# A change to a kernel

A Trainium2 kernel in Tile for eight cores. Each change is traced through the code before it is run; then its result is given, and at the end why.

## The inputs

From the reference program:

~~~python
kernel_name = 'mk_perceiver_d1_seqx_r8_101271'
~~~

The reference program's inputs, by name, type and shape, before any split over the cores:

~~~text
x: bfloat16 [2, 128, 256]
ctx_2048: bfloat16 [2, 2048, 256]
L0_xattn_Wq: bfloat16 [256, 256]
L0_xattn_Wk: bfloat16 [256, 256]
L0_xattn_Wv: bfloat16 [256, 256]
L0_attn_W_qkv: bfloat16 [256, 768]
L0_attn_b_qkv: bfloat16 [768]
L0_attn_W_out: bfloat16 [256, 256]
L0_attn_b_out: bfloat16 [256]
L0_ffn_gate_w: bfloat16 [64, 256]
L0_ffn_w_gate_up: bfloat16 [64, 352, 256]
L0_ffn_w_down: bfloat16 [64, 256, 176]
L0_ffn_ws_gate_up: bfloat16 [704, 256]
L0_ffn_ws_down: bfloat16 [256, 352]
~~~

## The kernel

This version passes the check below.

~~~python
import concourse.bass as bass
from concourse import mybir
from concourse.bass import MemoryType
from concourse.masks import make_identity
from contextlib import ExitStack
BF = mybir.dt.bfloat16
F32 = mybir.dt.float32
ACT = mybir.ActivationFunctionType
ALU = mybir.AluOpType
AX = mybir.AxisListType
ET = mybir.EngineType
HG = ("core_b", "hbm")
ALL8 = ("core_a", "core_b", "hbm")
def input_shard_spec():
    return {
        "x": ("core_a", None, None),
        "ctx_2048": ("core_a", None, None),
        "L0_xattn_Wk": (HG, None),
        "L0_xattn_Wv": (HG, None),
        "L0_attn_W_qkv": (None, HG),
        "L0_attn_b_qkv": (HG,),
        "L0_ffn_w_gate_up": (ALL8, None, None),
        "L0_ffn_w_down": (ALL8, None, None),
        "L0_ffn_ws_down": (None, ALL8),
    }
def bc(ap, axis, n):
    ap = ap.unsqueeze(axis)
    shape = list(ap.shape)
    shape[axis] = n
    return ap.to_broadcast(shape)
def kernel(tc, ins, outs):
    with ExitStack() as es:
        _kernel(tc, ins, outs, es)
def _kernel(tc, ins, outs, es):
    nc = tc.nc
    full = lambda h: h[tuple(slice(None) for _ in h.shape)]
    ins = {n: full(h) for n, h in ins.items()}
    out = full(outs[0])
    x_d, ctx_d = ins["x"], ins["ctx_2048"]
    groups = [list(range(8))]
    cst = es.enter_context(tc.tile_pool(name="cst", bufs=1))
    wrk = es.enter_context(tc.tile_pool(name="wrk", bufs=2))
    region = tc.manual_schedule(engines={ET.PE, ET.Activation, ET.DVE, ET.SP, ET.Pool})
    region.__enter__()
    xs = cst.tile([128, 256], BF, name="xs")
    wkv = cst.tile([128, 256], BF, name="wkv")
    wq = cst.tile([128, 2, 256], BF, name="wq")
    ctx = cst.tile([128, 16, 256], BF, name="ctx")
    starts, chunks = [0, 2, 4, 8, 12], [2, 2, 4, 4, 4]
    def load_ctx(c):
        s, n = starts[c], chunks[c]
        nc.sync.dma_start(
            out=ctx[:, s : s + n, :],
            in_=ctx_d[0, s * 128 : (s + n) * 128, :].rearrange("(p n) d -> p n d", n=n),
        )
    nc.scalar.dma_start(out=wq[:], in_=ins["L0_xattn_Wq"].rearrange("(o p) d -> p o d", p=128))
    nc.scalar.preload_act_table_set("natural_log_exp_and_others")
    nc.sync.dma_start(out=xs[:], in_=x_d[0])
    nc.sync.dma_start(out=wkv[0:64, :], in_=ins["L0_xattn_Wk"])
    nc.sync.dma_start(out=wkv[64:128, :], in_=ins["L0_xattn_Wv"])
    for c in range(5):
        load_ctx(c)
    ps = es.enter_context(tc.tile_pool(name="ps", bufs=1, space=MemoryType.PSUM))
    cnt = [0, 0, 0]
    def bk(b, shape, dt=F32):
        cnt[0] += 1
        return ps.tile(shape, dt, name=f"b{b}_{cnt[0]}", offset=2048 * b, bufs=1)
    def ps_s():
        cnt[1] += 1
        return bk(2 * (cnt[1] % 2), [128, 2, 512])
    def ps_tr(shape, dt=BF):
        cnt[2] += 1
        return bk(4 + cnt[2] % 2, shape, dt)
    def ps_pj(shape):
        return bk(6, shape)
    ones = cst.tile([128, 128], BF, name="ones")
    nc.vector.memset(ones[:], 1.0)
    eps5 = cst.tile([128, 1], F32, name="eps5")
    nc.vector.memset(eps5[:], 1e-5)
    eps6 = cst.tile([128, 1], F32, name="eps6")
    nc.vector.memset(eps6[:], 1e-6)
    pid = nc.vector.partition_id()
    grp = pid % 4
    bat = pid // 4
    idf = cst.tile([128, 128], F32, name="idf")
    make_identity(nc, idf[:])
    idb = cst.tile([128, 128], BF, name="idb")
    nc.vector.tensor_copy(idb[:], idf[:])
    acc = bk(7, [128, 2, 128])
    def warm(n):
        for _ in range(n):
            nc.tensor.matmul(
                acc[:, 0, :], lhsT=ones[:], rhs=ones[:], start=True, stop=True, skip_group_check=True
            )
    warm(26)
    wgu_d = ins["L0_ffn_w_gate_up"]
    gu = cst.tile([128, 2, 11, 256], BF, name="gu")
    wd = cst.tile([128, 2, 8, 176], BF, name="wd")
    wqkv = cst.tile([128, 2, 192], BF, name="wqkv")
    wout = cst.tile([64, 4, 256], BF, name="wout")
    boutb = cst.tile([128, 256], BF, name="boutb")
    brow = cst.tile([1, 192], BF, name="brow")
    gw = cst.tile([64, 256], BF, name="gw")
    sgu = cst.tile([44, 2, 256], BF, name="sgu")
    sd = cst.tile([128, 2, 44], BF, name="sd")
    nc.sync.dma_start(out=wqkv[:], in_=ins["L0_attn_W_qkv"].rearrange("(k p) n -> p k n", p=128))
    nc.sync.dma_start(out=brow[:], in_=ins["L0_attn_b_qkv"].unsqueeze(0))
    for s in range(2):
        nc.sync.dma_start(
            out=gu[:, s], in_=wgu_d[:, s * 176 : (s + 1) * 176, :].rearrange("e (j i) d -> e j i d", i=11)
        )
    nc.sync.dma_start(out=wout[:], in_=ins["L0_attn_W_out"].rearrange("(g p) n -> p g n", p=64))
    nc.sync.dma_start(out=boutb[:], in_=ins["L0_attn_b_out"].partition_broadcast(128))
    nc.sync.dma_start(out=gw[:], in_=ins["L0_ffn_gate_w"])
    for hh in range(2):
        nc.sync.dma_start(
            out=wd[:, hh], in_=ins["L0_ffn_w_down"][:, hh * 128 : (hh + 1) * 128, :].rearrange("e p f -> p e f")
        )
    wsg = ins["L0_ffn_ws_gate_up"].rearrange("(s f) d -> f s d", s=2)
    nc.sync.dma_start(out=sgu[:], in_=wsg[bass.ds(nc.sync.partition_id() * 44, 44), :, :])
    nc.sync.dma_start(out=sd[:], in_=ins["L0_ffn_ws_down"].rearrange("(k p) f -> p k f", p=128))
    vaug = cst.tile([128, 16, 8, 32], BF, name="vaug")
    for v in range(4):
        nc.gpsimd.memset(vaug[:, 4 * v : 4 * v + 4], 0.0)
        nc.gpsimd.memset(vaug[:, 4 * v : 4 * v + 4, :, 8:9], 1.0)
    vs = cst.tile([128, 4, 17], BF, name="vs")
    mpad = cst.tile([128, 4, 32], BF, name="mpad")
    wqk = cst.tile([128, 2, 2, 4, 32], BF, name="wqk")
    bpad = cst.tile([1, 2, 4, 32], BF, name="bpad")
    st1 = wrk.tile([128, 6], F32, name="st1")
    mv1 = wrk.tile([128, 2], F32, name="mv1")
    nc.vector.bn_stats(st1[:], xs[:])
    nc.vector.bn_aggr(mv1[:], st1[:])
    xc = wrk.tile([128, 256], BF, name="xc")
    nc.vector.tensor_scalar(xc[:], xs[:], mv1[:, 0:1], None, op0=ALU.subtract)
    epsq = wrk.tile([128, 1], F32, name="epsq")
    nc.vector.tensor_scalar(epsq[:], mv1[:, 1:2], 1e-5, 1e-6, op0=ALU.add, op1=ALU.mult)
    qmask = cst.tile([128, 4], F32, name="qmask")
    selx = cst.tile([128, 16], BF, name="selx")
    nc.vector.tensor_copy(selx[:], idb[:, bass.ds(pid * 16, 16)])
    nc.vector.tensor_reduce(
        qmask[:], idf[:].rearrange("p (c h d) -> p h c d", c=4, h=4), axis=AX.XY, op=ALU.add
    )
    def cp(eng, o, i):
        nc.vector.tensor_copy(o, i) if eng == "v" else nc.scalar.copy(o, i)
    kT = cst.tile([128, 8, 128], BF, name="kT")
    U = [dict() for _ in range(5)]
    def stepA(u, eng="v"):
        s, n = starts[u], chunks[u]
        ptr = ps_tr([128, n, 2, 128])
        for t in range(n):
            for k in range(2):
                nc.tensor.transpose(ptr[:, t, k, :], ctx[:, s + t, k * 128 : (k + 1) * 128], idb[:])
        cT = wrk.tile([128, 4, 2, 128], BF, name="cT")
        nc.vector.tensor_copy(cT[:, 0:n], ptr[:])
        U[u]["cT"] = cT
    def stepB(u, pk):
        n, cT = chunks[u], U[u]["cT"]
        for t in range(n):
            for k in range(2):
                nc.tensor.matmul(pk[:, t, :], lhsT=cT[:, t, k, :], rhs=wkvT[:, k, :], start=(k == 0), stop=(k == 1))
        U[u]["pk"] = pk
    def kview(t, n, s):
        return t.rearrange("p n (h d s) -> p (n h) d s", h=8, s=2)[:, :, :, s]
    def stepB2(u):
        n = chunks[u]
        kv = wrk.tile([128, 4, 128], BF, name="kv")
        nc.vector.tensor_copy(kv[:, 0:n], U[u]["pk"][:, 0:n])
        U[u]["kv"] = kv
    def stepC(u):
        s, n = starts[u], chunks[u]
        kv = U[u]["kv"][:, 0:n]
        ksq = wrk.tile([128, 32, 8], F32, name="ksq")
        nc.gpsimd.tensor_tensor(ksq[:, 0 : 8 * n], kview(kv, n, 0), kview(kv, n, 0), op=ALU.mult)
        nc.gpsimd.tensor_copy(vaug[:, s : s + n, :, 0:8].rearrange("p n h d -> p (n h) d"), kview(kv, n, 1))
        U[u]["ksq"] = ksq
    def stepD(u):
        n = chunks[u]
        ssk = wrk.tile([128, 32], F32, name="ssk")
        nc.vector.tensor_reduce(ssk[:, 0 : 8 * n], U[u]["ksq"][:, 0 : 8 * n], axis=AX.X, op=ALU.add)
        U[u]["ssk"] = ssk
    def stepE(u):
        m = 8 * chunks[u]
        lnk = wrk.tile([128, 32], F32, name="lnk")
        nc.scalar.activation(lnk[:, 0:m], U[u]["ssk"][:, 0:m], ACT.Ln, bias=eps6[:], scale=0.125)
        rk = wrk.tile([128, 32], F32, name="rk")
        nc.scalar.activation(rk[:, 0:m], lnk[:, 0:m], ACT.Exp, scale=-0.5)
        U[u]["rk"] = rk
    def stepF(u, src):
        m = 8 * chunks[u]
        kh = wrk.tile([128, 32, 8], BF, name="kh")
        nc.vector.tensor_tensor(kh[:, 0:m], src, bc(U[u]["rk"][:, 0:m], 2, 8), op=ALU.mult)
        U[u]["kh"] = kh
    def stepG(u):
        s, n = starts[u], chunks[u]
        pkt = ps_tr([128, n // 2, 128])
        khf = U[u]["kh"][:].rearrange("p a d -> p (a d)")
        for t in range(n // 2):
            nc.tensor.transpose(pkt[:, t, :], khf[:, t * 128 : (t + 1) * 128], idb[:])
        nc.vector.tensor_copy(kT[:, s // 2 : (s + n) // 2, :], pkt[:])
    pxc = bk(1, [128, 2, 128], BF)
    for k in range(2):
        nc.tensor.transpose(pxc[:, k, :], xc[:, k * 128 : (k + 1) * 128], idb[:])
    xcT = cst.tile([128, 2, 128], BF, name="xcT")
    nc.vector.tensor_copy(xcT[:], pxc[:])
    warm(3)
    wqT = cst.tile([128, 2, 2, 32], BF, name="wqT")
    pwq = [bk(0, [128, 2, 128], BF), bk(3, [128, 2, 128], BF)]
    for k in range(2):
        for o in range(2):
            nc.tensor.transpose(pwq[k][:, o, :], wq[:, o, k * 128 : (k + 1) * 128], idb[:])
        nc.vector.tensor_copy(wqT[:, k], pwq[k][:, :, bass.ds(grp * 32, 32)])
    wkvT = cst.tile([128, 2, 128], BF, name="wkvT")
    p = bk(4, [128, 2, 128], BF)
    for k in range(2):
        nc.tensor.transpose(p[:, k, :], wkv[:, k * 128 : (k + 1) * 128], idb[:])
    nc.scalar.copy(wkvT[:], p[:])
    pq = bk(1, [128, 64])
    for k in range(2):
        nc.tensor.matmul(
            pq[:], lhsT=xcT[:, k, :], rhs=wqT[:, k].rearrange("p o c -> p (o c)"), start=(k == 0), stop=(k == 1)
        )
    sq = wrk.tile([128, 64], F32, name="sq")
    nc.scalar.activation(sq[:], pq[:], ACT.Square)
    ssq = wrk.tile([128, 8], F32, name="ssq")
    nc.vector.tensor_reduce(ssq[:], sq[:].rearrange("p (h d) -> p h d", d=8), axis=AX.X, op=ALU.add)
    warm(2)
    stepA(0)
    lnq = wrk.tile([128, 8], F32, name="lnq")
    nc.scalar.activation(lnq[:], ssq[:], ACT.Ln, bias=epsq[:], scale=0.125)
    rq = wrk.tile([128, 8], F32, name="rq")
    nc.scalar.activation(rq[:], lnq[:], ACT.Exp, scale=-0.5)
    warm(4)
    pk0 = bk(2, [128, 2, 128])
    stepB(0, pk0)
    qh = wrk.tile([128, 2, 8, 8], BF, name="qh")
    for c in range(2):
        nc.vector.tensor_tensor(qh[:, c], pq[:].rearrange("p (h d) -> p h d", d=8), bc(rq[:], 2, 8), op=ALU.mult)
    stepA(1)
    ksq0 = wrk.tile([128, 32, 8], F32, name="ksq")
    nc.scalar.activation(ksq0[:, 0:16], kview(pk0[:], 2, 0), ACT.Square)
    U[0]["ksq"] = ksq0
    stepD(0)
    pqT = [bk(0, [128, 128], BF), bk(3, [128, 128], BF)]
    for c in range(2):
        nc.tensor.transpose(pqT[c][:], qh[:].rearrange("p c h d -> p (c h d)"), idb[:])
    warm(3)
    stepE(0)
    pk1 = bk(4, [128, 2, 128])
    stepB(1, pk1)
    qbd = cst.tile([128, 4, 128], BF, name="qbd")
    qbdf = qbd[:].rearrange("p h q -> p (h q)")
    for h in range(4):
        if h % 2 == 0:
            nc.vector.tensor_scalar(qbd[:, h, :], pqT[0][:], qmask[:, h : h + 1], None, op0=ALU.mult)
        else:
            nc.scalar.mul(qbd[:, h, :], pqT[1][:], qmask[:, h : h + 1])
    stepF(0, kview(pk0[:], 2, 0))
    ksq1 = wrk.tile([128, 32, 8], F32, name="ksq")
    nc.scalar.activation(ksq1[:, 0:16], kview(pk1[:], 2, 0), ACT.Square)
    U[1]["ksq"] = ksq1
    warm(4)
    pkt0 = bk(1, [128, 128], BF)
    nc.tensor.transpose(pkt0[:], U[0]["kh"][:].rearrange("p a d -> p (a d)")[:, 0:128], idb[:])
    nc.vector.tensor_copy(kT[:, 0, :], pkt0[:])
    stepD(1)
    nc.scalar.copy(vaug[:, 0:2, :, 0:8].rearrange("p n h d -> p (n h) d"), kview(pk0[:], 2, 1))
    stepE(1)
    nc.scalar.copy(vaug[:, 2:4, :, 0:8].rearrange("p n h d -> p (n h) d"), kview(pk1[:], 2, 1))
    stepA(2)
    stepF(1, kview(pk1[:], 2, 0))
    sps, pts = {}, {}
    def S(t):
        sp = ps_s()
        for j in range(2):
            r = 64 * (t % 2) + 32 * j
            nc.tensor.matmul(
                sp[:, j, :], lhsT=kT[r : r + 32, t // 2, :], rhs=qbdf[r : r + 32, :], start=True, stop=True,
                tile_position=(r, 0),
            )
        sps[t] = sp
    def E(t):
        pt = wrk.tile([128, 2, 4, 128], BF, name="p", bufs=3)
        nc.scalar.activation(pt[:].rearrange("p j h q -> p j (h q)"), sps[t][:], ACT.Exp, scale=float(8 ** -0.5))
        pts[t] = pt
    def PV(t):
        for j in range(2):
            for h in range(4):
                nc.tensor.matmul(
                    acc[32 * h : 32 * h + 32, j, :], lhsT=vaug[:, t, 4 * j + h, :], rhs=pts[t][:, j, h, :],
                    start=(t == 0 and j == 0), stop=(t == 15), tile_position=(0, 32 * h), skip_group_check=True,
                )
    guT = cst.tile([128, 2, 2, 11, 128], BF, name="guT")
    wdT = cst.tile([128, 12, 256], BF, name="wdT")
    sguT = cst.tile([128, 2, 2, 44], BF, name="sguT")
    gwT = cst.tile([128, 2, 64], BF, name="gwT")
    wdf = wd[:].rearrange("p h e f -> p h (e f)")
    def trG(s, i0, n, eng):
        p = ps_tr([128, 2, 4, 128])
        for k in range(2):
            for i in range(n):
                nc.tensor.transpose(p[:, k, i, :], gu[:, s, i0 + i, k * 128 : (k + 1) * 128], idb[:])
        cp(eng, guT[:, s, :, i0 : i0 + n, :], p[:, :, 0:n, :])
    def trD(i0, n, eng):
        p = ps_tr([128, 4, 2, 128])
        for i in range(n):
            for k in range(2):
                nc.tensor.transpose(p[:, i, k, :], wdf[:, k, i0 + i :: 11], idb[:])
        cp(eng, wdT[:, i0 : i0 + n, :].rearrange("p i (k h) -> p i k h", k=2), p[:, 0:n, :, :])
    def trS(eng):
        p = ps_tr([128, 2, 2, 44])
        for s in range(2):
            for k in range(2):
                nc.tensor.transpose(p[:, s, k, :], sgu[:, s, k * 128 : (k + 1) * 128], idb[0:44, 0:44])
        cp(eng, sguT[:], p[:])
        p = ps_tr([44, 2, 128])
        for k in range(2):
            nc.tensor.transpose(p[:, k, :], sd[:, k, :], idb[:])
        cp(eng, wdT[0:44, 11, :].rearrange("p (k h) -> p k h", k=2), p[:])
        p = ps_tr([128, 2, 64])
        for k in range(2):
            nc.tensor.transpose(p[:, k, :], gw[:, k * 128 : (k + 1) * 128], idb[0:64, 0:64])
        cp(eng, gwT[:], p[:])
    def prep(u, step):
        if step == "A":
            stepA(u)
        elif step == "B":
            pk = ps_pj([128, chunks[u], 128])
            stepB(u, pk)
        elif step == "B2":
            stepB2(u)
            stepC(u)
        elif step == "D":
            stepD(u)
        elif step == "E":
            stepE(u)
        elif step == "F":
            stepF(u, kview(U[u]["kv"][:, 0 : chunks[u]], chunks[u], 0))
        elif step == "G":
            stepG(u)
    x1 = cst.tile([128, 8, 64], BF, name="x1")
    def stepAh(u, h):
        s = starts[u] + 2 * h
        ptr = ps_tr([128, 2, 2, 128])
        for t in range(2):
            for k in range(2):
                nc.tensor.transpose(ptr[:, t, k, :], ctx[:, s + t, k * 128 : (k + 1) * 128], idb[:])
        if h == 0:
            U[u]["cT"] = wrk.tile([128, 4, 2, 128], BF, name="cT")
        nc.vector.tensor_copy(U[u]["cT"][:, 2 * h : 2 * h + 2], ptr[:])
    def stepBh(u, h):
        if h == 0:
            U[u]["pk"] = bk(6, [128, 4, 128])
        pk, cT = U[u]["pk"], U[u]["cT"]
        for t in (2 * h, 2 * h + 1):
            for k in range(2):
                nc.tensor.matmul(pk[:, t, :], lhsT=cT[:, t, k, :], rhs=wkvT[:, k, :], start=(k == 0), stop=(k == 1))
    def stepV(u, eng):
        s, n = starts[u], chunks[u]
        eng.tensor_copy(
            vaug[:, s : s + n, :, 0:8].rearrange("p n h d -> p (n h) d"), kview(U[u]["kv"][:, 0:n], n, 1)
        )
    def stepC2(u):
        n = chunks[u]
        ksq = wrk.tile([128, 32, 8], F32, name="ksq")
        k_ = kview(U[u]["kv"][:, 0:n], n, 0)
        nc.vector.tensor_tensor(ksq[:, 0 : 8 * n], k_, k_, op=ALU.mult)
        U[u]["ksq"] = ksq
        stepV(u, nc.gpsimd)
    gq = []
    for s_ in range(2):
        for i in range(11):
            gq.append((s_, i))
    def trW(n, eng="v"):
        blks = [gq.pop(0) for _ in range(n)]
        p = ps_tr([128, n, 2, 128])
        for a, (s, i) in enumerate(blks):
            for k in range(2):
                nc.tensor.transpose(p[:, a, k, :], gu[:, s, i, k * 128 : (k + 1) * 128], idb[:])
        if all(b[0] == blks[0][0] for b in blks):
            s, i = blks[0]
            cp(eng, guT[:, s, :, i : i + n, :].rearrange("p k i c -> p i k c"), p[:])
        else:
            for a, (s, i) in enumerate(blks):
                cp(eng, guT[:, s, :, i, :], p[:, a])
    U[2]["pk"] = bk(6, [128, 4, 128])
    S(0)
    warm(8)
    S(1)
    stepB(2, U[2]["pk"])
    stepG(1)
    region.__exit__(None, None, None)
    es.enter_context(tc.manual_schedule(engines={ET.PE, ET.Activation, ET.DVE, ET.SP}))
    def sq2():
        ksq = wrk.tile([128, 32, 8], F32, name="ksq")
        nc.scalar.activation(ksq[:], kview(U[2]["pk"][:], 4, 0), ACT.Square)
        U[2]["ksq"] = ksq
        stepD(2)
        nc.vector.tensor_copy(
            vaug[:, 4:8, :, 0:8].rearrange("p n h d -> p (n h) d"), kview(U[2]["pk"][:], 4, 1)
        )
    def slotF(u):
        stepF(u, kview(U[u]["kv"][:], 4, 0))
    pre = {2: 2, 6: 3, 10: 4}
    post = {
        0: lambda: (sq2(), stepAh(3, 0)),
        1: lambda: (stepE(2), stepF(2, kview(U[2]["pk"][:], 4, 0)), stepAh(3, 1)),
        2: lambda: (stepBh(3, 0), stepBh(3, 1), stepB2(3), stepC(3)),
        3: lambda: trW(2),
        4: lambda: (stepAh(4, 0), stepD(3)),
        5: lambda: (stepE(3), slotF(3), stepAh(4, 1)),
        6: lambda: (stepBh(4, 0), stepBh(4, 1), stepB2(4), stepC(4)),
        7: lambda: trW(2),
        8: lambda: (trW(2), stepD(4)),
        9: lambda: (stepE(4), slotF(4), trW(2)),
    }
    for t in range(16):
        E(t)
        if t in pre:
            stepG(pre[t])
        if t + 2 < 16:
            S(t + 2)
        PV(t)
        post.get(t, lambda: trW(2))()
        if t == 10:
            cc1_ctx = tc.collective(replica_groups=groups, shared_outs=[x1[:]], sems=1)
            cc1 = cc1_ctx.__enter__()
            nc.gpsimd.memset(vs[:], 1.0)
            nc.gpsimd.memset(mpad[:], 0.0)
            nc.gpsimd.memset(bpad[:], 0.0)
            w4 = wqkv[:].rearrange("p k (h c) -> p k h c", c=48)
            for s in range(2):
                for k in range(2):
                    nc.gpsimd.tensor_copy(wqk[:, s, k], w4[:, k, :, 16 * s : 16 * s + 32])
            for s in range(2):
                nc.gpsimd.tensor_copy(
                    bpad[:, s, :, 0:16], brow[:].rearrange("p (h c) -> p h c", c=48)[:, :, 16 * s : 16 * s + 16]
                )
    accs = wrk.tile([128, 2, 128], F32, name="accs")
    nc.scalar.copy(accs[:, 0, :], acc[:, 0, :])
    nc.vector.tensor_copy(accs[:, 1, :], acc[:, 1, :])
    po = ps_pj([128, 2, 4, 32])
    for j in range(2):
        nc.tensor.transpose(po[:, j].rearrange("p h d -> p (h d)"), accs[:, j, :], idf[:])
    rden = wrk.tile([128, 2, 4], F32, name="rden")
    nc.vector.reciprocal(rden[:], po[:, :, :, 8])
    o1 = wrk.tile([128, 2, 4, 8], F32, name="o1")
    nc.vector.tensor_tensor(
        o1[:].rearrange("p j h d -> p (j h) d"), po[:, :, :, 0:8].rearrange("p j h d -> p (j h) d"),
        bc(rden[:].rearrange("p j h -> p (j h)"), 2, 8), op=ALU.mult,
    )
    mine = wrk.tile([128, 2, 32], BF, name="mine")
    nc.vector.tensor_tensor(
        mine[:], o1[:].rearrange("p j h d -> p j (h d)"),
        xs[:].rearrange("p (j c) -> p j c", j=2)[:, :, bass.ds(grp * 32, 32)], op=ALU.add,
    )
    (recv,) = cc1.sems
    inc = cc1.remote_dma_broadcast_einops(
        x1[:], mine[:].rearrange("p j c -> p (j c)"), remote_sem=recv, repeat="R p f -> S p R f"
    )
    cc1.wait_inc(recv, inc, acquire=[x1[:]])
    cc1_ctx.__exit__(None, None, None)
    selr = cst.tile([128, 16], BF, name="selr")
    with nc.allow_low_precision(reason="0/1 mask"):
        nc.vector.tensor_reduce(selr[:], idf[:].rearrange("p (r a) -> p a r", r=8), axis=AX.X, op=ALU.add)
    esel = cst.tile([8, 128], BF, name="esel")
    nc.vector.tensor_copy(esel[:].rearrange("e (f j) -> e f j", j=16), bc(idf[0:8, 0:8], 2, 16))
    while gq:
        trW(min(4, len(gq)))
    trD(0, 4, "v")
    trS("s")
    pb = ps_pj([128, 2])
    for s in range(2):
        nc.tensor.matmul(
            pb[:, s : s + 1], lhsT=bpad[:, s].rearrange("p h c -> p (h c)"), rhs=ones[0:1, 0:1], start=True, stop=True
        )
    bqkv = cst.tile([128, 2], F32, name="bqkv")
    nc.vector.tensor_copy(bqkv[:], pb[:])
    at = cst.tile([64, 8, 128], BF, name="at")
    cc2_ctx = tc.collective(replica_groups=groups, shared_outs=[at[:]], sems=1)
    cc2 = cc2_ctx.__enter__()
    def rstd_of(var, name):
        ln = wrk.tile([128, 1], F32, name="ln_" + name)
        nc.scalar.activation(ln[:], var, ACT.Ln, bias=eps5[:])
        r = wrk.tile([128, 1], F32, name="r_" + name)
        nc.scalar.activation(r[:], ln[:], ACT.Exp, scale=-0.5)
        return r
    x1o = x1[:, bass.ds(bat * 4, 4), :]
    st2 = wrk.tile([128, 6], F32, name="st2")
    nc.vector.bn_stats(st2[:], x1o)
    mv2 = wrk.tile([128, 2], F32, name="mv2")
    nc.vector.bn_aggr(mv2[:], st2[:])
    r2 = rstd_of(mv2[:, 1:2], "2")
    x1b = cst.tile([128, 2, 2, 4, 32], F32, name="x1b")
    for b in range(2):
        nc.gpsimd.tensor_tensor(
            x1b[:, b].rearrange("p j g c -> p g j c"), x1[:, 4 * b : 4 * b + 4, :].rearrange("p g (j c) -> p g j c", j=2),
            boutb[:].rearrange("p (j g c) -> p g j c", j=2, g=4), op=ALU.add,
        )
    xn = wrk.tile([128, 2, 4, 32], BF, name="xn")
    nc.vector.tensor_scalar(
        xn[:].rearrange("p j g c -> p g j c"), x1o.rearrange("p g (j c) -> p g j c", j=2),
        mv2[:, 0:1], r2[:], op0=ALU.subtract, op1=ALU.mult,
    )
    xnf = xn[:].rearrange("p j g c -> p (j g c)")
    p = ps_tr([128, 2, 128])
    for k in range(2):
        nc.tensor.transpose(p[:, k, :], xnf[:, k * 128 : (k + 1) * 128], idb[:])
    xnT = wrk.tile([128, 2, 128], BF, name="xnT")
    nc.vector.tensor_copy(xnT[:], p[:])
    pqs = ps_tr([128, 128], F32)
    pks = ps_tr([128, 128], F32)
    pvs = ps_pj([128, 64])
    for k in range(2):
        nc.tensor.matmul(pqs[:], lhsT=wqk[:, 0, k].rearrange("p h c -> p (h c)"), rhs=xnT[:, k, :], start=(k == 0), stop=(k == 1))
    for k in range(2):
        nc.tensor.matmul(pks[:], lhsT=wqk[:, 1, k].rearrange("p h c -> p (h c)"), rhs=xnT[:, k, :], start=(k == 0), stop=(k == 1))
    w4 = wqkv[:].rearrange("p k (h c) -> p k h c", c=48)
    b4 = brow[:].rearrange("p (h c) -> p h c", c=48)
    nc.tensor.matmul(pvs[:], lhsT=ones[0:1, 0:128], rhs=b4[:, :, 32:48], start=True, stop=False)
    for k in range(2):
        nc.tensor.matmul(pvs[:], lhsT=xnT[:, k, :], rhs=w4[:, k, :, 32:48], start=False, stop=(k == 1))
    qsT = wrk.tile([128, 128], BF, name="qsT")
    nc.vector.tensor_scalar(qsT[:], pqs[:], bqkv[:, 0:1], None, op0=ALU.add)
    ksT = wrk.tile([128, 128], BF, name="ksT")
    nc.scalar.activation(ksT[:], pks[:], ACT.Identity, bias=bqkv[:, 1:2])
    nc.scalar.copy(vs[:, :, 0:16], pvs[:].rearrange("p (h d) -> p h d", d=16))
    for hp in range(2):
        s = ps_s()
        for u in range(2):
            r = 32 * (2 * hp + u)
            nc.tensor.matmul(s[:, u, 0:128], lhsT=qsT[r : r + 16, :], rhs=ksT[r : r + 16, :], start=True, stop=True, tile_position=(r, 0))
        nc.vector.tensor_reduce(mpad[:, 2 * hp : 2 * hp + 2, 0:1], s[:, :, 0:128], axis=AX.X, op=ALU.max, negate=True)
    pm = ps_tr([128, 128])
    nc.tensor.transpose(pm[:], mpad[:].rearrange("p h c -> p (h c)"), idb[:])
    mT = wrk.tile([128, 128], BF, name="mT")
    nc.vector.tensor_copy(mT[:], pm[:])
    ss = []
    for hp in range(2):
        s = ps_s()
        ss.append(s)
        for u in range(2):
            r = 32 * (2 * hp + u)
            nc.tensor.matmul(s[:, u, 0:128], lhsT=ksT[r : r + 16, :], rhs=qsT[r : r + 16, :], start=True, stop=False, tile_position=(r, 0))
    pt = wrk.tile([128, 4, 128], BF, name="pt")
    for hp in range(2):
        for u in range(2):
            r = 32 * (2 * hp + u)
            nc.tensor.matmul(ss[hp][:, u, 0:128], lhsT=ones[r : r + 1, 0:128], rhs=mT[r : r + 1, :], start=False, stop=True, tile_position=(r, 0))
        nc.scalar.activation(pt[:, 2 * hp : 2 * hp + 2, :], ss[hp][:, :, 0:128], ACT.Exp, scale=0.25)
    pa = ps_pj([128, 4, 17])
    for h in range(4):
        nc.tensor.matmul(pa[:, h, :], lhsT=pt[:, h, :], rhs=vs[:, h, :], start=True, stop=True)
    rs = wrk.tile([128, 4], F32, name="rs")
    nc.vector.reciprocal(rs[:], pa[:, :, 16])
    ao = wrk.tile([128, 4, 16], BF, name="ao")
    nc.vector.tensor_tensor(ao[:], pa[:, :, 0:16], bc(rs[:], 2, 16), op=ALU.mult)
    pao = ps_tr([64, 128])
    nc.tensor.transpose(pao[:], ao[:].rearrange("p h d -> p (h d)"), idb[:])
    mine2 = wrk.tile([64, 128], BF, name="mine2")
    nc.vector.tensor_copy(mine2[:], pao[:])
    (recv,) = cc2.sems
    inc = cc2.remote_dma_broadcast_einops(at[:], mine2[:], remote_sem=recv, repeat="R p f -> S p R f")
    cc2.wait_inc(recv, inc, acquire=[at[:]])
    cc2_ctx.__exit__(None, None, None)
    trD(4, 4, "v")
    trD(8, 3, "v")
    rv = cst.tile([128, 512], BF, name="rv")
    cc3_ctx = tc.collective(replica_groups=groups, shared_outs=[rv[:]], sems=1)
    cc3 = cc3_ctx.__enter__()
    def ps_gu():
        cnt[1] += 1
        return bk(2 * (cnt[1] % 3), [128, 2, 512])
    def ps_ms(shape, dt=F32):
        return bk(6, shape, dt)
    y = bk(7, [128, 2, 256])
    x2 = cst.tile([128, 2, 256], F32, name="x2")
    xT = cst.tile([128, 2, 256], BF, name="xT")
    mv3 = cst.tile([128, 2, 2], F32, name="mv3")
    xn3 = cst.tile([128, 2, 256], BF, name="xn3")
    px = ps_gu()
    for b in range(2):
        for g in range(4):
            nc.tensor.matmul(px[:, b, 0:256], lhsT=at[:, 4 * b + g, :], rhs=wout[:, g, :], start=(g == 0), stop=(g == 3))
    r3 = []
    for b in range(2):
        nc.vector.tensor_tensor(
            x2[:, b, :], px[:, b, 0:256], x1b[:, b].rearrange("p j g c -> p (j g c)"), op=ALU.add
        )
        st3 = wrk.tile([128, 6], F32, name="st3")
        nc.vector.bn_stats(st3[:], x2[:, b, :])
        nc.vector.bn_aggr(mv3[:, b, :], st3[:])
        r3.append(rstd_of(mv3[:, b, 1:2], "3"))
    for b in range(2):
        nc.vector.tensor_scalar(
            xn3[:, b, :], x2[:, b, :], mv3[:, b, 0:1], r3[b][:], op0=ALU.subtract, op1=ALU.mult
        )
    pxt = ps_gu()[:].rearrange("p a c -> p (a c)").bitcast(BF).rearrange("p (b k t) -> p b k t", b=2, k=8)
    for b in range(2):
        for k in range(2):
            nc.tensor.transpose(pxt[:, b, k, :], xn3[:, b, k * 128 : (k + 1) * 128], idb[:])
        cp("vs"[b], xT[:, :, b * 128 : (b + 1) * 128], pxt[:, b, 0:2])
    pl = ps_ms([128, 2, 64])
    for b in range(2):
        for k in range(2):
            nc.tensor.matmul(
                pl[:, b, :], lhsT=xT[:, k, b * 128 : (b + 1) * 128], rhs=gwT[:, k, :], start=(k == 0), stop=(k == 1)
            )
    top = wrk.tile([128, 2, 8], F32, name="top")
    ntop = wrk.tile([128, 2], F32, name="ntop")
    ex = wrk.tile([128, 2, 64], F32, name="ex")
    s64 = wrk.tile([128, 2], F32, name="s64")
    s6 = wrk.tile([128, 2], F32, name="s6")
    w = wrk.tile([128, 2, 64], F32, name="w")
    for b in range(2):
        nc.vector.max(top[:, b, :], pl[:, b, :])
    nc.vector.tensor_scalar(ntop[:], top[:, :, 0], -1.0, None, op0=ALU.mult)
    for b in range(2):
        nc.scalar.activation(ex[:, b, :], pl[:, b, :], ACT.Exp, bias=ntop[:, b : b + 1], accum_out=s64[:, b : b + 1])
    nc.scalar.preload_act_table_set("silu_and_others")
    hall = cst.tile([128, 12, 256], BF, name="hall")
    gus, sgs = {}, {}
    pairs = [[11, 0], [1, 2], [3, 4], [5, 6], [7, 8], [9, 10]]
    def GU(n):
        pg = ps_gu()
        for g in range(2):
            for a, i in enumerate(pairs[n]):
                m = 128 if i < 11 else 44
                for k in range(2):
                    lhsT = guT[:, g, k, i, :] if i < 11 else sguT[:, g, k, :]
                    nc.tensor.matmul(
                        pg[0:m, g, a * 256 : a * 256 + 256], lhsT=lhsT, rhs=xT[:, k, :], start=(k == 0), stop=(k == 1)
                    )
        gus[n] = pg
    def parts(n):
        if n == 0:
            return [(44, slice(0, 256), 11, 1), (128, slice(256, 512), 0, 1)]
        return [(128, slice(0, 512), pairs[n][0], 2)]
    def SI(n):
        sg = wrk.tile([128, 512], BF, name="sg", bufs=3)
        for m, c, _, _ in parts(n):
            nc.scalar.activation(sg[0:m, c], gus[n][0:m, 0, c], ACT.Silu)
        sgs[n] = sg
    def HU(n):
        for m, c, i, q in parts(n):
            nc.vector.tensor_tensor(
                hall[0:m, i : i + q, :].rearrange("p i t -> p (i t)"), sgs[n][0:m, c], gus[n][0:m, 1, c], op=ALU.mult
            )
    def HC(n, eng):
        for m, c, i, q in parts(n):
            if i < 11:
                eng.tensor_tensor(hall[:, i : i + q, :], hall[:, i : i + q, :], bc(comb[:], 1, q), op=ALU.mult)
    order = [11, 0, 1, 2, 3, 4, 5, 6, 7, 8, 9, 10]
    def DN(n):
        for i in pairs[n]:
            m = 128 if i < 11 else 44
            for b in range(2):
                nc.tensor.matmul(
                    y[:, b, :], lhsT=hall[0:m, i, b * 128 : (b + 1) * 128], rhs=wdT[0:m, i, :],
                    start=(i == 11 and b == 0), stop=(i == 10), skip_group_check=True,
                )
    GU(0)
    for b in range(2):
        nc.vector.scalar_tensor_tensor(
            w[:, b, :], pl[:, b, :], top[:, b, 5:6], ex[:, b, :], op0=ALU.is_ge, op1=ALU.mult, accum_out=s6[:, b : b + 1]
        )
    den = wrk.tile([128, 2], F32, name="den")
    nc.vector.scalar_tensor_tensor(den[:], s64[:], 1e-20, s6[:], op0=ALU.mult, op1=ALU.add)
    rd = wrk.tile([128, 2], F32, name="rd")
    nc.vector.reciprocal(rd[:], den[:])
    cmb = wrk.tile([128, 2, 8], BF, name="cmb")
    nc.vector.tensor_tensor(cmb[:], w[:, :, bass.ds(pid * 8, 8)], bc(rd[:], 2, 8), op=ALU.mult)
    GU(1)
    pc = ps_ms([8, 2, 128], BF)
    for b in range(2):
        nc.tensor.transpose(pc[:, b, :], cmb[:, b, :], idb[:])
    combT = cst.tile([8, 256], BF, name="combT")
    nc.vector.tensor_copy(combT[:], pc[:].rearrange("p b t -> p (b t)"))
    SI(0)
    SI(1)
    HU(0)
    GU(2)
    pcb = ps_ms([128, 256])
    nc.tensor.matmul(pcb[:], lhsT=esel[:], rhs=combT[:], start=True, stop=True)
    comb = cst.tile([128, 256], BF, name="comb")
    nc.vector.tensor_copy(comb[:], pcb[:])
    HC(0, nc.vector)
    for n in range(3, 7):
        if n < 6:
            GU(n)
        SI(n - 1)
        HU(n - 2)
        HC(n - 2, nc.vector if n == 6 else nc.gpsimd)
        DN(n - 3)
    HU(5)
    HC(5, nc.vector)
    DN(4)
    DN(5)
    ys = wrk.tile([128, 2, 256], BF, name="ys")
    nc.vector.tensor_copy(ys[:, 0], y[:, 0])
    nc.scalar.copy(ys[:, 1], y[:, 1])
    (recv,) = cc3.sems
    inc = cc3.remote_dma_broadcast_einops(
        rv[:], ys[:].rearrange("p b h -> p (b h)"), remote_sem=recv, rearrange="R (S a) c -> S (R a) c", sizes={"a": 16}
    )
    x2s = cst.tile([128, 2, 2, 256], BF, name="x2s")
    nc.gpsimd.tensor_copy(x2s[:, 0], x2[:])
    nc.gpsimd.tensor_tensor(x2s[:, 1], x2[:], x2s[:, 0], op=ALU.subtract)
    cc3.wait_inc(recv, inc, acquire=[rv[:]])
    cc3_ctx.__exit__(None, None, None)
    fin = cst.tile([128, 512], BF, name="fin")
    cc4_ctx = tc.collective(replica_groups=groups, shared_outs=[fin[:]], sems=1)
    cc4 = cc4_ctx.__enter__()
    pr = ps_ms([16, 512])
    for v in range(2):
        nc.tensor.matmul(
            pr[:], lhsT=selx[:], rhs=x2s[:, v].rearrange("p b h -> p (b h)"), start=(v == 0), stop=False
        )
    nc.tensor.matmul(pr[:], lhsT=selr[:], rhs=rv[:], start=False, stop=True)
    rsum = wrk.tile([16, 512], BF, name="rsum")
    nc.vector.tensor_copy(rsum[:, 0:256], pr[:, 0:256])
    nc.scalar.copy(rsum[:, 256:512], pr[:, 256:512])
    (recv,) = cc4.sems
    inc = cc4.remote_dma_broadcast_einops(fin[:], rsum[:], remote_sem=recv, repeat="R a c -> S (R a) c")
    cc4.wait_inc(recv, inc, acquire=[fin[:]])
    cc4_ctx.__exit__(None, None, None)
    nc.sync.dma_start(out=out.rearrange("b p h -> p b h"), in_=fin[:].rearrange("p (b h) -> p b h", b=2))
~~~

## The check

Each version is built for the chip and then run in the instruction-level simulator with its race detector on. The run must end, and the outputs must be finite and agree with the reference within bounds. A version can fail by a data race, a semaphore race, a deadlock, NaN or inf, wrong values, a read of memory that it has not written, or a refusal by the build. The simulator fills memory that was never written with NaN and refuses most reads of bytes that still belong to an earlier tile. Tile gives a tile its slot at its first write; tiles of one tag take their slots in the order in which the code first writes them, while other ready work may be reordered; a deadlock over slots is found when the kernel is built.

## Change 1, to the kernel above

~~~diff
--- before.py
+++ after.py
@@ -266,7 +266,6 @@
     stepD(1)
     nc.scalar.copy(vaug[:, 0:2, :, 0:8].rearrange("p n h d -> p (n h) d"), kview(pk0[:], 2, 1))
     stepE(1)
-    nc.scalar.copy(vaug[:, 2:4, :, 0:8].rearrange("p n h d -> p (n h) d"), kview(pk1[:], 2, 1))
     stepA(2)
     stepF(1, kview(pk1[:], 2, 0))
     sps, pts = {}, {}
@@ -339,15 +338,17 @@
         elif step == "G":
             stepG(u)
     x1 = cst.tile([128, 8, 64], BF, name="x1")
-    def stepAh(u, h):
+    def stepAh(u, h, part="pv"):
         s = starts[u] + 2 * h
-        ptr = ps_tr([128, 2, 2, 128])
-        for t in range(2):
-            for k in range(2):
-                nc.tensor.transpose(ptr[:, t, k, :], ctx[:, s + t, k * 128 : (k + 1) * 128], idb[:])
-        if h == 0:
-            U[u]["cT"] = wrk.tile([128, 4, 2, 128], BF, name="cT")
-        nc.vector.tensor_copy(U[u]["cT"][:, 2 * h : 2 * h + 2], ptr[:])
+        if "p" in part:
+            ptr = U[u][f"ptr{h}"] = ps_tr([128, 2, 2, 128])
+            for t in range(2):
+                for k in range(2):
+                    nc.tensor.transpose(ptr[:, t, k, :], ctx[:, s + t, k * 128 : (k + 1) * 128], idb[:])
+        if "v" in part:
+            if h == 0:
+                U[u]["cT"] = wrk.tile([128, 4, 2, 128], BF, name="cT")
+            nc.vector.tensor_copy(U[u]["cT"][:, 2 * h : 2 * h + 2], U[u][f"ptr{h}"][:])
     def stepBh(u, h):
         if h == 0:
             U[u]["pk"] = bk(6, [128, 4, 128])
@@ -385,9 +386,10 @@
                 cp(eng, guT[:, s, :, i, :], p[:, a])
     U[2]["pk"] = bk(6, [128, 4, 128])
     S(0)
-    warm(8)
     S(1)
     stepB(2, U[2]["pk"])
+    warm(8)
+    nc.vector.tensor_copy(vaug[:, 2:4, :, 0:8].rearrange("p n h d -> p (n h) d"), kview(pk1[:], 2, 1))
     stepG(1)
     region.__exit__(None, None, None)
     es.enter_context(tc.manual_schedule(engines={ET.PE, ET.Activation, ET.DVE, ET.SP}))
@@ -401,23 +403,23 @@
         )
     def slotF(u):
         stepF(u, kview(U[u]["kv"][:], 4, 0))
-    pre = {2: 2, 6: 3, 10: 4}
+    pre = {2: lambda: (stepG(2), stepAh(3, 1, "v"), stepBh(3, 0))}
     post = {
         0: lambda: (sq2(), stepAh(3, 0)),
-        1: lambda: (stepE(2), stepF(2, kview(U[2]["pk"][:], 4, 0)), stepAh(3, 1)),
-        2: lambda: (stepBh(3, 0), stepBh(3, 1), stepB2(3), stepC(3)),
-        3: lambda: trW(2),
-        4: lambda: (stepAh(4, 0), stepD(3)),
-        5: lambda: (stepE(3), slotF(3), stepAh(4, 1)),
-        6: lambda: (stepBh(4, 0), stepBh(4, 1), stepB2(4), stepC(4)),
+        1: lambda: (stepE(2), stepF(2, kview(U[2]["pk"][:], 4, 0)), stepAh(3, 1, "p")),
+        2: lambda: (stepBh(3, 1), stepB2(3), stepC(3)),
+        3: lambda: stepAh(4, 0),
+        4: lambda: (stepD(3), stepE(3), stepAh(4, 1)),
+        5: lambda: (slotF(3), stepBh(4, 0), stepG(3)),
+        6: lambda: (stepBh(4, 1), stepB2(4), stepC(4)),
         7: lambda: trW(2),
-        8: lambda: (trW(2), stepD(4)),
-        9: lambda: (stepE(4), slotF(4), trW(2)),
+        8: lambda: (stepD(4), stepE(4), trW(2)),
+        9: lambda: (slotF(4), trW(2), stepG(4)),
     }
     for t in range(16):
         E(t)
         if t in pre:
-            stepG(pre[t])
+            pre[t]()
         if t + 2 < 16:
             S(t + 2)
         PV(t)
~~~

### Trace

**Step 1. The hunks.**
- Hunk 1 removes `nc.scalar.copy(vaug[:, 2:4, ...], kview(pk1[:], 2, 1))`: one ACT read of `pk1` (bank 4) and one write of `vaug` blocks 2 and 3.
- Hunk 2 splits `stepAh` into part "p" (transposes into `ptr`, kept as `U[u]["ptr0"]` or `"ptr1"`) and part "v" (tile `cT` and the DVE copy).
- Hunk 3 moves `warm(8)` (bank 7) behind `stepB(2)` and adds a DVE `tensor_copy` from `pk1` into `vaug[:, 2:4]` before `stepG(1)`.
- Hunk 4 rewrites `pre` and `post`: banks 4 and 5 through `ps_tr`, bank 6 through `pk`, tags `cT`, `kh`, `kv`, `ksq`, `ssk`, `lnk`, `rk`, and the number of `trW` calls.
- Hunk 5 calls `pre[t]()`.

**Step 2. Who writes `vaug[:, 2:4]` before `PV(2)`?** The new copy takes over the same source and target. `kview(pk1[:], 2, 1)` is [128, 16, 8] fp32 in PSUM, and the target is `p (n h) d` with 16 groups of 8, bf16 in SBUF. It has one PSUM input and an SBUF output; the Trainium skill (PSUM) allows VectorE to read PSUM and limits it to one tensor input from there, so it is legal. The gpsimd memset of block group `v = 0` comes earlier in the code, and the overlap is a tracked dependency. `PV(2)` and `PV(3)` come after the region, so they read written bytes.

**Step 3. Does `pk1` still own bank 4 at the later read?** Count `ps_tr`, which gives `4 + cnt % 2`: `stepA(0)` is 1, bank 5; `stepA(1)` is 2, bank 4; then `pk1 = bk(4, ...)`; `stepA(2)` is 3, bank 5; `stepG(1)` is 4, bank 4. `S(0)` takes banks 2 and 3, `S(1)` banks 0 and 1, `stepB(2)` bank 6, and `warm` bank 7. Nothing enters bank 4 between `stepB(1)` and `stepG(1)`. The new copy precedes `stepG(1)` in the code; the release of `pk1` includes it in any case, and the transposes must wait.

Can that wait close a cycle? DVE runs `stepA(2)`'s copy, `stepF(1)`, the new copy, then `stepG(1)`'s copy. The new copy needs only earlier work, such as `stepB(1)` and the old memset. PE reaches `stepG(1)` after work that needs no later DVE instruction. No cycle arises.

**Step 4. Does the moved `warm(8)` disturb a sum?** It writes `acc[:, 0, :]` with `start=True`, before `PV(0)`. `PV(0)` starts each quadrant again with `start=(t == 0 and j == 0)`; `j = 1` then finds clear bits and overwrites. `S(0)` and `S(1)` read `kT[:, 0, :]`, written from `pkt0`. The move leaves the results alone.

**Step 5. Trips 0 to 2: the split `ptr`.**
- Trip 0: `sq2()`, then `stepAh(3, 0)`: count 5, bank 5, both parts. `cT` for u = 3 takes the slot of u = 1, last read by `stepB(1)`.
- Trip 1: `stepE(2)`, `stepF(2)`, then `stepAh(3, 1, "p")`: count 6, bank 4, after `pkt` of `stepG(1)` was copied out. `ptr1` stays live.
- Trip 2, `pre`: `stepG(2)` is count 7, bank 5, whose `ptr0` was copied in trip 0. So the live `ptr1` in bank 4 is not in its way. `stepAh(3, 1, "v")` then reads `U[3]["ptr1"]`, stored under that name in trip 1, and writes `cT[:, 2:4]` of the tile made in trip 0.

DVE order is the `stepG(2)` copy, then the `ptr1` copy; the PE transposes of `stepG(2)` need `kh` from trip 1. `stepBh(3, 0)` reads `cT` 0 and 1. Each wait points backwards.

**Step 6. Bank 6 with halves separated by other matmuls.** `stepBh(3, 0)` first writes the new `pk`; the old `U[2]["pk"]` had its last readers in `sq2()` and `stepF(2)`, trips 0 and 1. Then `S(4)` and `PV(2)` run before `stepBh(3, 1)`. Could the second half's `start` harm the first? Per the Trainium skill (PSUM), `first_mm` clears bits and not data, and `t = 0, 1` have already had `stop`. The first half survives, and `stepB2(3)` reads only after all four. For u = 4: `stepBh(4, 0)` in trip 5 follows `stepB2(3)` in trip 2, and `stepBh(4, 1)` in trip 6 precedes `stepB2(4)`. The same argument holds.

**Step 7. Trips 3 to 9, banks and tags.** Count 8 is `stepAh(4, 0)`, bank 4, after the `ptr1` copy; its `cT` takes the slot of u = 2, finished by `stepB(2)`, while u = 3 was consumed in trip 2. Count 9 is `stepAh(4, 1)`, bank 5, after the `stepG(2)` copy. Count 10 is `stepG(3)`, bank 4. Trips 7, 8 and 9 have `trW` on banks 5, 4, 5, then `stepG(4)` on bank 4, copied out by DVE in trip 8.

With `bufs=2`, `kh` of u = 3 replaces u = 1, used by `stepG(1)`, and u = 4 replaces u = 2, used in trip 2. `kv`, `ksq`, `ssk`, `lnk` and `rk` of u = 3 all meet their last reader by trip 5. `stepD(3)` in trip 4 follows `stepC(3)` in trip 2, which supplies `ksq` from Pool; `stepD(4)` in trip 8 follows trip 6.

**Step 8. Is `kT` ready for each `S`?** `S(4)` at t = 2 needs `kT[:, 2]`: `stepG(2)` in `pre` writes `kT[:, 2:4]`. `S(8)` at t = 6 needs `kT[:, 4]`: `stepG(3)` in trip 5 writes 4:6. `S(12)` at t = 10 needs `kT[:, 6]`: `stepG(4)` in trip 9 writes 6:8. `PV(8)` and `PV(12)` read `vaug` from `stepC(3)` and `stepC(4)`, issued in trips 2 and 6. The order holds for each.

**Step 9. Does any `gu` block go missing?** `trW(2)` now runs in trips 7 to 15, nine times, 18 blocks of 22. `while gq` then takes `min(4, 4)`: blocks (1, 7) to (1, 10), one `s`, tile [128, 4, 2, 128] bf16, 2048 bytes, exactly one bank. The copy writes `guT[:, 1, :, 7:11, :]`, in bounds. The pair (0, 10), (1, 0) goes through the `else` branch. The changed parity after the loop still gives `pqs` and `pks` different banks, as they are consecutive counts.

**Step 10. Weighing.** No race, missing write or cycle appears. The riskiest new access is `ptr1` held in bank 4 across `stepG(2)`; it closes because `stepG(2)` draws bank 5 and `stepAh(3, 1, "v")` precedes count 8. The later read of `pk1` closes by standing before `stepG(1)`. The forecast is a pass.

Verdict before the run: it passes the check (chance of passing: 93 in 100).

### Result

The version passed the check.

## Why change 1 passed

A near version deadlocked:

~~~text
concourse.bass_interp.DeadlockException: Deadlock detected!
Tile b4_18_354 (needed by I-355, InstMatmult from kernel.py::199) is waiting for a slot of tag 'offset=8192 bytes=2048 bufs=1 align_bytes=32' of pool 'ps' (bufs=1); all of that tag's slots are held by b4_12_285.
If the tiles on a line above must be live at the same time, raise bufs= for their tag or give some of them another tag.
If tiles on the same bytes must be live at the same time, give one of them other bytes, for example with offset= or a larger ring window.
Core 0, ins I-356, InstTensorCopy from kernel.py::200 deadlocked waiting for instruction I-355, InstMatmult from kernel.py::199 to complete in instruction I-356
[cut]
~~~

From that version to this one:

~~~diff
--- before.py
+++ after.py
@@ -390,6 +390,6 @@
     stepB(2, U[2]["pk"])
     warm(8)
+    nc.vector.tensor_copy(vaug[:, 2:4, :, 0:8].rearrange("p n h d -> p (n h) d"), kview(pk1[:], 2, 1))
     stepG(1)
-    nc.vector.tensor_copy(vaug[:, 2:4, :, 0:8].rearrange("p n h d -> p (n h) d"), kview(pk1[:], 2, 1))
     region.__exit__(None, None, None)
     es.enter_context(tc.manual_schedule(engines={ET.PE, ET.Activation, ET.DVE, ET.SP}))
~~~

The weak place is bank 4. `pk1 = bk(4, [128, 2, 128])` is read last by the added DVE copy into `vaug[:, 2:4]`, and `stepG(1)` draws the same bank through `ps_tr` (count 4). The pool has one slot there, so the transposes into the new tile cannot start until every reader of `pk1` is done. DVE runs under `tc.manual_schedule`, so its order is the code's order. In this version the copy stands before `stepG(1)`. It needs only `stepB(1)` and earlier work, so `pk1` is released, the transposes run, and the copy into `kT` follows.

The near version has the copy after `stepG(1)`. Its message shows the cycle: tile `b4_18_354`, needed by `I-355` (a transpose in `stepG`), waits for the slot held by `b4_12_285`. Counting the `bk` calls makes number 12 `pk1` and number 18 the tile of `stepG(1)`. `I-356`, the DVE copy in `stepG`, waits for `I-355`, and the copy that would free `pk1` is queued behind `I-356`.

The rule comes from the code (`bufs=1` at a fixed offset, manual order) and the message.

The held `ptr1` closes likewise: `stepG(2)` draws bank 5, and the DVE copy of `ptr1` precedes the next bank 4 tile.

The trace in hindsight. The forecast was right. Step 3 decided it: it counts `stepG(1)` into bank 4, places the new copy before it and asks whether the wait closes a cycle, which is the cycle the near version met. One false step: step 1 says "Hunk 5 calls `pre[t]()`", but the diff has four hunks and that line is in the fourth. Recounted and right: banks for counts 1 to 14, the `kT` ranges, 18 of 22 `gu` blocks in nine `trW` calls, and 2048 bytes for the last tile. The pass settles the doubts on `ptr1` and on the split `stepBh` in the simulator only; on a chip, not run.

To carry over. When a read of a PSUM tile is moved under a manual schedule, find the next tile on the same single-slot bank and check that the read stands, on its engine's queue, before any instruction that waits for that next tile.
